# Language-routed LoRA adapters, polynomial terms and two gated feed-forward blocks

A Trainium2 kernel in raw Bass, and a series of changes to it. Each change is traced through the code, then its result is given.

The kernel processes 1024 tokens as two halves of 512 columns. The feed-forward weights stream in pieces through four slots of `raw`; the scalar engine copies each piece to a high part, and the vector engine subtracts to form the low part, which lets the tensor engine multiply with split operands. Most gate and up chunks use seven block products (`p1` to `p7`) over six PSUM banks, and the second weight set is first merged with an update that the tensor engine computes and the vector engine adds in place. The sync queue loads the weight pieces and stores the outputs, and the GpSimd queue loads the adapters and the small tables. Everything is ordered by counting semaphores such as `w_ready`, `hi_w`, `merged` and `half_read`, whose thresholds are computed from piece and chunk numbers.

## The inputs

The reference program's inputs, by name, type and shape:

~~~text
x: float32 [8, 128, 512]
itok_B_0_7: int32 [8]
itok_B_0_23: int32 [8]
L0_cond_W: float32 [512, 512]
L0_cond_Wr: float32 [8, 512]
L0_cond_A: float32 [8, 16, 512]
L0_cond_B: float32 [8, 512, 16]
L0_attn_up_w: float32 [128, 512]
L0_attn_gate_w: float32 [128, 512]
L0_attn_local_point: float32 [128]
L0_attn_local_approx_output: float32 [512, 128]
L0_attn_fuse_weight: float32 [512, 128, 6]
L0_attn_discount_factor: float32 [6]
L0_attn_ffn_gate_w: float32 [1248, 512]
L0_attn_ffn_up_w: float32 [1248, 512]
L0_attn_ffn_down_w: float32 [512, 1248]
L0_cond2_W: float32 [512, 512]
L0_cond2_b: float32 [512]
L0_cond2_lora_As: float32 [32, 512, 16]
L0_cond2_lora_Bs: float32 [32, 16, 512]
L0_ffn_w1: float32 [1376, 512]
L0_ffn_w3: float32 [1376, 512]
L0_ffn_w2: float32 [512, 1376]
L0_ffn_lora_A1: float32 [16, 512]
L0_ffn_lora_B1: float32 [1376, 16]
L0_ffn_lora_A3: float32 [16, 512]
L0_ffn_lora_B3: float32 [1376, 16]
L0_ffn_lora_A2: float32 [16, 1376]
L0_ffn_lora_B2: float32 [512, 16]
~~~

## The kernel

This version passes the check below. Parts that the changes do not touch are left out, as marked.

~~~python
from contextlib import ExitStack
import concourse.bass as bass
from concourse import mybir
ALU = mybir.AluOpType
ACT = mybir.ActivationFunctionType
AX = mybir.AxisListType
F32 = mybir.dt.float32
F32R = mybir.dt.float32r
I32 = mybir.dt.int32
BF16 = mybir.dt.bfloat16
P = 128
BATCH, SEQ, D = 8, 128, 512
TOKENS = BATCH * SEQ
HALVES = 2
N = TOKENS // HALVES
TILES = N // P
KC = D // P
EXPERTS, RANK = 8, 16
SLOTS = 32
ORDERS = 6
THD = 2.5
F1, F2 = 1248, 1376
C1, C2 = -(-F1 // P), -(-F2 // P)
SCALING = 2.0
LANG_BIAS = 5.0
BIG = 3.0e38
P_CW = 0
P_CA = P_CW + KC
P_CB = P_CA + 1
P_UP = P_CB + 1
P_GATE = P_UP + 1
P_AP = P_GATE + 1
P_FFN = P_AP + 1 + ORDERS
PHASES = (((0, 5), (5, 5)), ((0, 6), (6, 5)))
CLASSIC = (0, 2)
RING = 4
WARM = 39
KS = 96
LO_A = slice(64, 96)
LO_B = slice(32, 64)
SU_LOADS = 6
S2_B = 3 * D
KB = TILES * RANK
TOP, BOTTOM = slice(0, KB), slice(KB, 2 * KB)
S_WR = 0
S_LP = S_WR + KC * EXPERTS
S_B2 = S_LP + 1
S_DISC = S_B2 + KC
S_REV = S_DISC + ORDERS
S_IOTA = S_REV + EXPERTS
S_MASK = S_IOTA + EXPERTS
S_ID = S_MASK + TILES
S_COLS = S_ID + P
FIRST = ([("x", 0, 0), ("w", 0, 0)] + [("x", 0, c) for c in range(1, KC)]
         + [("w", 0, 1), ("x", 1, 0), ("x", 1, 1), ("w", 0, 2), ("x", 1, 2), ("x", 1, 3), ("w", 0, 3)])
OUTPUTS = ([(0, c, slice(0, N), KC + c) for c in range(KC)] + [(1, c, slice(0, N), c) for c in range(KC - 1)]
           + [(1, KC - 1, slice(0, N // 2), KC - 1), (1, KC - 1, slice(N // 2, N), KC)])
SLOT = [p % RING for p in range(P_FFN)]
P_CHUNK, P_HALF, P_FULL = ([], []), [], []
for _s in range(2):
    for _ph, (_c0, _n) in enumerate(PHASES[_s]):
        for _i in range(_n):
            P_CHUNK[_s].append(len(SLOT))
            SLOT += [0, 1] if _i % 2 == 0 else [3, 2]
        if _ph == 0:
            P_HALF.append(len(SLOT))
            SLOT += [2, 3, 2, 3, 2] if _s == 0 else [0, 1, 2, 3, 2, 3]
        else:
            P_FULL.append(len(SLOT))
            SLOT += [2, 3, 0, 1, 2]
    if _s == 0:
        P_S13 = len(SLOT)
        P_S2 = P_S13 + 1
        P_W2 = P_S2 + 4
        SLOT += [3, 0, 1, 2, 3, 0, 1, 2, 3]
PIECES = len(SLOT)
PLANE = 7 * 256
# ... lines 78 to 81 left out
RAWS = {"A11": (0, 2816), "A21": (256, 2560), "A12": (512, 2304), "A22": (768, 2048)}
SUMS = {"S1": 1024, "S2": 1280, "S3": 1536, "S4": 1792}
OPERAND = {"A11": (0, 1536), "A12": (256, 1280), "A22": (512, 1024),
# ... lines 85 to 87 left out
BANK_A, BANK_B, BANK_C, BANK_E = (2, 4), (3, 5), 1, 0
PASS = ((0, 2, 3, 1), (0, 4, 5, 1))
def x_count(h, c):
    return KC * h + c + 1
def place(s, c):
    for ph, (c0, n) in enumerate(PHASES[s]):
        if c0 <= c < c0 + n:
            return ph, c - c0, n
def build(nc, x, ids_b, slot_ids, small, pieces, lora_a, lora_b, stk_up, out):
    with ExitStack() as ctx:
        def sb(name, shape, dt=F32):
            return ctx.enter_context(nc.sbuf_tensor(name, shape, dt))
        def sem(name):
            return ctx.enter_context(nc.semaphore(name))
        AT = 16512
        SLOT_BYTES = 2 * N * 4
        HT_AT, G_AT = AT, AT + 14 * SLOT_BYTES
        sb("arena", [P, 26 * SLOT_BYTES // 4])
        HT = nc.alloc_sbuf_tensor_at("HT", [P, 7, 2, 2, N], F32R, offset=HT_AT)
        G = nc.alloc_sbuf_tensor_at("G", [P, 12, 2, N], F32R, offset=G_AT)
        HF = nc.alloc_sbuf_tensor_at("HF", [P, HALVES, KC, N], F32, offset=HT_AT + T2 * 2 * SLOT_BYTES)
        HF2 = [nc.alloc_sbuf_tensor_at(f"HF2{g}", [P, 2, N], F32, offset=G_AT + g * SLOT_BYTES) for g in (5, 7, 9, 11)]
        X = sb("X", [P, HALVES, KC, N])
        WU = sb("WU", [P, 2, 2, PLANE], F32R)
        DW = sb("DW", [P, 2, 2, N], F32R)
        raw = sb("raw", [P, 6, N])
        T = sb("T", [P, 8, N])
        ga_raw = sb("ga_raw", [P, BATCH * KC * RANK])
        S13 = sb("S13", [KS, D], F32R)
        S2 = sb("S2", [KS, 4 * D], F32R)
        SU = sb("SU", [KS, 4 * P], F32R)
        su_raw = sb("su_raw", [KS, 4 * P])
        WR = sb("WR", [P, KC, 2, EXPERTS], F32R)
        sm = sb("sm", [P, S_COLS])
        idb = sb("idb", [P, BATCH], I32)
        idf = sb("idf", [P, BATCH])
        slot_i = sb("slot_i", [1, BATCH], I32)
        slot_f = sb("slot_f", [1, 3, BATCH])
        slot_ok = sb("slot_ok", [1, BATCH], I32)
        warm = sb("warm", [P, P], BF16)
        unused = sb("unused", [P, 1])
        coef = sb("coef", [P, ORDERS])
        lang = sb("lang", [P, BATCH, EXPERTS])
        lg = sb("lg", [P, BATCH, EXPERTS])
        lg2 = sb("lg2", [P, BATCH, EXPERTS])
        eq = sb("eq", [P, 2, BATCH, EXPERTS])
        one1 = sb("one1", [P, BATCH, EXPERTS])
        one2 = sb("one2", [P, BATCH, EXPERTS])
        col = sb("col", [P, 8, BATCH])
        PS = ctx.enter_context(nc.psum_tensor("PS", [P, 8, N], F32))
        PB = [PS[:, i, :] for i in range(8)]
        raw_flat = raw[:].rearrange("p a n -> p (a n)")
        wu_flat = WU[:].rearrange("p a b n -> p (a b n)")
        def wu_at(k):
            return wu_flat[:, k:k + 2 * N].rearrange("p (b n) -> p b n", b=2)
        XS = [[HT[:, T2 + k // 2, k % 2] for k in range(KC)], [G[:, KC + k] for k in range(KC)]]
        CW = [G[:, k] for k in range(KC)]
        CA, CB, UPW, GATEW = G[:, 8], G[:, 9], DW[:, 0], DW[:, 1]
        GATED = [G[:, 10], G[:, 11]]
        APW = [wu_at(2 * N * m) for m in range(ORDERS + 1)]
        TERM = [[G[:, 2 * m + h] if m < ORDERS else DW[:, h] for m in range(ORDERS + 1)] for h in range(HALVES)]
        H = [[HT[:, (B11, B21)[c // 2], c % 2] for c in range(KC)], [HT[:, (B12, B22)[c // 2], c % 2] for c in range(KC)]]
# ... lines 150 to 153 left out
        MASKED = [wu_at(0), wu_at(2 * N)]
        gb_raw = T[:, 6:8, :]
        LT = T[0:2 * EXPERTS, 6:8, :]
        HFQ = [{B11: HF[:, 0, 0:2], B21: HF[:, 0, 2:4], B12: HF[:, 1, 0:2], B22: HF[:, 1, 2:4]},
               {B11: HF2[0][:], B21: HF2[1][:], B12: HF2[2][:], B22: HF2[3][:]}]
        LOGITS, LOWB, GATEST = (0, 2), (1, 6), (2, 0)
        LOGITST = LOGITS[0]
        BASE1 = ((3, 7, 4, 5), (0, 1, 2, 3))
        UPB, GATEB = (4, 6), (5, 7)
        APB = ((0, 1, 2, 3), (4, 5, 6, 7))
        CLASSB = (((0, 1), (2, 3)), ((4, 5), (0, 1)))
        DOWNB = ((4, 5, 6, 7), (0, 1, 2, 3))
        LOW2B = (4, 1)
        MERGEB = (6, 7, 6, 7, 0)
        BASE2 = ((5, 6, 7, 0), (2, 3, 4, 5))
        x_in = [[sem(f"x_in{h}{c}") for c in range(KC)] for h in range(HALVES)]
        small_in = sem("small_in")
        ids_in = sem("ids_in")
        slots_in = sem("slots_in")
        raw_in = [sem(f"raw_in{s}") for s in range(RING)]
# ... lines 174 to 242 left out
        def f32(ap):
            return ap.bitcast(F32)
        def raw_slot(p):
            k = (0, 1, 4, 5)[SLOT[p]]
            return raw[:, k, :]
        def raw_count(p):
            return 16 * SLOT[:p + 1].count(SLOT[p])
        def before_in_slot(p):
            return max(q for q in range(p) if SLOT[q] == SLOT[p])
        def term_count(h, m):
            return 2 * (m - 1) + h + 1
        def split_count(h, m):
            return 2 * h + m + 1 if m < 2 else 2 * m + h + 1
        def a2_part(h, part):
            return A2S[:, h, :].rearrange("p (k a b r) -> p k a b r", k=KC, a=2, b=TILES)[:, :, part]
        def a2_raw(h):
            return (ga_raw[:, h * KC * KB:(h + 1) * KC * KB]
                    .rearrange("p (b k r) -> p k b r", k=KC, b=TILES))
        def fast(s, c):
            return c if s == 0 else C1 + c - CLASSIC[1]
        def unit(s, c):
            return C1 * s + c
        def merge_of(c):
            return c if c < 6 else 12 + (c - 6)
        MERGE_HALF, MERGE_FULL = 6, 17
        def par(s, c):
            return place(s, c)[1] % 2
        def wu_set(s, c):
            return (par(s, c) + s) % 2
        def wu_prior(s, c):
            ph, i, _ = place(s, c)
            return c - 2 if i >= 2 or place(s, c - 1)[1] % 2 == 1 else (c - 1 if i == 0 else c - 3)
        def g_pair(s, c, part):
            i = place(s, c)[1]
            return G[:, 2 * i:2 * i + 2, part, :]
        def g_of(s, c, h):
            return G[:, 2 * place(s, c)[1] + h]
        def full_w(s, j):
            return DW[:, j] if j < 2 else wu_at(2 * PLANE * (1 - s) + 2 * N * (j - 2))
        block = ctx.enter_context(nc.Block())
        @block.sync
        def _(sp):
            for kind, h, c in FIRST:
                if kind == "x":
                    sp.dma_start(X[:, h, c, :], x[h, c]).then_inc(x_in[h][c], 16)
                else:
                    sp.dma_start(raw_slot(P_CW + c), pieces[P_CW + c]).then_inc(raw_in[SLOT[P_CW + c]], 16)
            for p in range(RING, PIECES):
                sp.wait_ge(w_ready, before_in_slot(p) + 1)
                sp.dma_start(raw_slot(p), pieces[p]).then_inc(raw_in[SLOT[p]], 16)
            for n, (h, c, cols, _) in enumerate(OUTPUTS):
                sp.wait_ge(out_ready, n + 1)
                sp.dma_start(out[h, c, :, cols], X[:, h, c, cols]).then_inc(out_done, 16)
            sp.wait_ge(out_done, 16 * len(OUTPUTS))
        @block.gpsimd
        def _(pool):
            pool.dma_start(sm[:], small).then_inc(small_in, 16)
            pool.dma_start(idb[:], ids_b).then_inc(ids_in, 16)
            pool.dma_start(slot_i[:], slot_ids).then_inc(slots_in, 16)
            pool.wait_ge(slots_ok, 1)
            for b in range(BATCH):
                s = pool.value_load(slot_ok[0:1, b:b + 1], min_val=0, max_val=SLOTS - 1)
                pool.dma_start(ga_raw[:, b * KC * RANK:(b + 1) * KC * RANK], lora_a[s]).then_inc(lora_a_in, 16)
            pool.dma_start(su_raw[:], stk_up[0]).then_inc(su_in, 16)
            pool.wait_ge(t_ready, 4)
            for b in range(BATCH):
                s = pool.value_load(slot_ok[0:1, b:b + 1], min_val=0, max_val=SLOTS - 1)
                for row in (b % TILES * RANK, KB + b % TILES * RANK):
                    pool.dma_start(gb_raw[row:row + RANK, b // TILES, :], lora_b[s]).then_inc(lora_b_in, 16)
            for q in range(1, SU_LOADS):
                pool.wait_ge(su_ready, q)
                pool.dma_start(su_raw[:], stk_up[q]).then_inc(su_in, 16)
        @block.scalar
        def _(act):
            def copy(o, i):
                return nc.scalar.activation(o, i, ACT.Copy)
            def x_hi(h, c):
                act.wait_ge(x_in[h][c], 16)
                copy(XS[h][c][:, 0, :], X[:, h, c, :]).then_inc(hi_x, 1)
            def w_hi(p, dst):
                act.wait_ge(raw_in[SLOT[p]], raw_count(p))
                copy(dst[:, 0, :], raw_slot(p)).then_inc(hi_w, 1)
            def gate_low(h):
                act.wait_ge(low_mul, h + 1)
                copy(GATED[h][:, 0, :], T[:, 2 + h, :]).then_inc(hi_low, 1)
            def base_hi(h, c):
# ... lines 329 to 332 left out
                hi.then_inc(hi_base, 1)
            act.wait_ge(warm_ready, 1)
            nc.scalar.activation(unused[:], warm[:, 0:1], ACT.Exp)
            for kind, h, c in FIRST:
# ... lines 337 to 340 left out
                else:
# ... lines 342 to 344 left out
                    act.wait_ge(small_in, 16)
                    copy(WR[:, :, 0, :], sm[:, S_WR:S_WR + KC * EXPERTS].rearrange("p (k e) -> p k e", k=KC)).then_inc(hi_wr, 1)
            w_hi(P_CA, CA)
            w_hi(P_CB, CB)
# ... lines 349 to 364 left out
            for m in range(ORDERS + 1):
                p = P_AP + m
                act.wait_ge(raw_in[SLOT[p]], raw_count(p))
                scale = coef[:, m - 1:m] if m else 1.0
                nc.scalar.activation(APW[m][:, 0, :], raw_slot(p), ACT.Copy, scale=scale).then_inc(hi_w, 1)
# ... lines 370 to 385 left out
            for m in range(2, ORDERS + 1):
                for h in range(HALVES):
                    term_hi(h, m)
            def t_hi(op, src, made, count):
                act.wait_ge(t_made, made)
                copy(HT[:, op, :, 0, :], src).then_inc(hi_t, 1)
            def part1_hi(s, c, free, n):
                act.wait_ge(free, n)
                p = P_CHUNK[s][c]
                if s == 0:
                    act.wait_ge(raw_in[SLOT[p]], raw_count(p))
                else:
                    act.wait_ge(merged, merge_of(c) + 1)
                k = par(s, c)
                copy(WU[:, wu_set(s, c), 0, PART1[k]], raw_flat[:, RAW1[k]]).then_inc(hi_w, 1)
            def part2_hi(s, c, free, n):
                act.wait_ge(free, n)
                act.wait_ge(sums_done, fast(s, c) + 1)
                k = par(s, c)
                copy(WU[:, wu_set(s, c), 0, PART2[k]], raw_flat[:, RAW2[k]]).then_inc(hi_w, 1)
            def half_hi(s, q):
                if s == 1 and q == 4:
                    act.wait_ge(pass_done, 12)
                elif q >= 2:
                    act.wait_ge(half_read, (0, 4)[s] + q - (2 if q == 5 and s else 1))
                p = P_HALF[s] + q
                if s == 0:
                    act.wait_ge(raw_in[SLOT[p]], raw_count(p))
                else:
                    act.wait_ge(merged, MERGE_HALF + q + 1)
                copy(DW[:, q % 2, 0, :], raw_slot(p)).then_inc(hi_w, 1)
            def full_hi(s, j):
                if j == 0:
                    act.wait_ge(pass_done, 8 * s + 8)
                if j == 2:
                    act.wait_ge(p4_done, fast(s, (8, 9)[s]) + 1)
                p = P_FULL[s] + j
                if s == 0:
                    act.wait_ge(raw_in[SLOT[p]], raw_count(p))
                else:
                    act.wait_ge(merged, MERGE_FULL + j + 1)
                copy(full_w(s, j)[:, 0, :], raw_slot(p)).then_inc(hi_w, 1)
            def copy_ab(s, c, free, n):
# ... lines 429 to 432 left out
            def copy_bc(s, c, free, n):
                act.wait_ge(free, n)
                act.wait_ge(p6_done, fast(s, c) + 1)
                copy(PB[BANK_C], PB[BANK_B[par(s, c)]]).then_inc(copied_bc, 1)
            def copy_e(s, c):
                if fast(s, c):
                    act.wait_ge(added_d, fast(s, c))
                act.wait_ge(p5_done, fast(s, c) + 1)
                copy(T[:, 4, :], PB[BANK_E]).then_inc(copied_e, 1)
            def silu_of(s, c, h, done, n, bank):
                act.wait_ge(done, n)
                if unit(s, c):
                    act.wait_ge(g_mul[h], unit(s, c))
                nc.scalar.activation(T[:, h, :], PB[bank], ACT.Silu).then_inc(silu[h], 1)
            def fast_silu(s, c, h):
                k = par(s, c)
                silu_of(s, c, h, (p2_done, p3_done)[h], fast(s, c) + 1, (BANK_A, BANK_B)[h][k])
            def g_hi(s, c):
                for h in range(HALVES):
                    act.wait_ge(g_mul[h], unit(s, c) + 1)
                copy(g_pair(s, c, 0), T[:, 2:4, :]).then_inc(hi_g, 1)
            def steady(s, c):
                part1_hi(s, c + 1, p4_done, fast(s, wu_prior(s, c + 1)) + 1)
                copy_bc(s, c, g_mul[0], unit(s, c))
                g_hi(s, c - 1)
                copy_e(s, c)
                part2_hi(s, c + 1, p4_done, fast(s, wu_prior(s, c + 1)) + 1)
                fast_silu(s, c, 0)
                copy_ab(s, c + 1, silu[1], unit(s, c - 1) + 1)
                fast_silu(s, c, 1)
            def su_hi(q):
                act.wait_ge(su_in, 16 * (q + 1))
                if q:
                    act.wait_ge(merge_done, merge_of(2 * q - 1) + 1)
                copy(SU[:], su_raw[:]).then_inc(hi_su, 1)
            act.wait_ge(upgate_done, 4)
            t_hi(T1, HFQ[0][B11], 1, 1)
# ... lines 470 to 481 left out
            fast_silu(0, 0, 0)
            copy_ab(0, 1, res_added, 6)
            fast_silu(0, 0, 1)
            for c in range(1, 4):
                steady(0, c)
            copy_bc(0, 4, g_mul[0], 4)
            g_hi(0, 3)
            copy_e(0, 4)
            half_hi(0, 0)
            fast_silu(0, 4, 0)
            half_hi(0, 1)
            fast_silu(0, 4, 1)
            g_hi(0, 4)
            half_hi(0, 2)
            half_hi(0, 3)
# ... lines 497 to 504 left out
            fast_silu(0, 5, 0)
            copy_ab(0, 6, pass_added, 7)
            fast_silu(0, 5, 1)
            for c in range(6, 9):
                steady(0, c)
            copy_bc(0, 9, g_mul[0], 9)
            g_hi(0, 8)
            copy_e(0, 9)
            full_hi(0, 0)
            full_hi(0, 1)
            fast_silu(0, 9, 0)
            full_hi(0, 2)
            fast_silu(0, 9, 1)
            g_hi(0, 9)
            full_hi(0, 3)
            full_hi(0, 4)
            act.wait_ge(raw_in[SLOT[P_S13]], raw_count(P_S13))
            copy(S13[:], raw_slot(P_S13)[0:KS]).then_inc(hi_w, 1)
            for k in range(4):
                act.wait_ge(raw_in[SLOT[P_S2 + k]], raw_count(P_S2 + k))
                copy(S2[:, k * D:(k + 1) * D], raw_slot(P_S2 + k)[0:KS]).then_inc(hi_w, 1)
            def x1_hi(h):
                act.wait_ge(down1_done, KC * (h + 1))
# ... lines 528 to 555 left out
            def classic_silu(c, h):
                silu_of(1, c, h, classic_done, 4 * c + 2 * h + 1, CLASSB[c][h][0])
# ... lines 558 to 634 left out
        def _(dve):
# ... lines 636 to 640 left out
            V = nc.vector
            def lo(dst, full, hi):
                return V.tensor_tensor(dst, full, f32(hi), ALU.subtract)
            def x_lo(h, c):
                dve.wait_ge(hi_x, KC * h + c + 1)
                lo(XS[h][c][:, 1, :], X[:, h, c, :], XS[h][c][:, 0, :]).then_inc(x_ready, 1)
            def w_lo(p, dst):
                dve.wait_ge(hi_w, p + 1)
                lo(dst[:, 1, :], raw_slot(p), dst[:, 0, :]).then_inc(w_ready, 1)
            def small_col(a, n=1):
                return sm[:, a:a + n]
            full = [P, BATCH, EXPERTS]
            def over_e(ap):
                return ap.unsqueeze(2).to_broadcast(full)
# ... lines 655 to 689 left out
            def base_lo(h, c):
                dve.wait_ge(hi_base, KC * h + c + 1)
                lo(H[h][c][:, 1, :], PB[BASE1[h][c]][:], H[h][c][:, 0, :]).then_inc(base_ready, 1)
# ... lines 693 to 767 left out
            def t_add(dst, a, b):
                V.tensor_tensor(dst, a, b, ALU.subtract).then_inc(t_made, 1)
            def t_lo(op, src, n):
                dve.wait_ge(hi_t, n)
                lo(HT[:, op, :, 1, :], src, HT[:, op, :, 0, :]).then_inc(t_ready, 1)
            def raws(s, c, name):
                a = RAWS[name][par(s, c)]
                return raw_flat[:, a:a + 256]
            def sum_at(name):
                return raw_flat[:, SUMS[name]:SUMS[name] + 256]
            def sums(s, c):
                p = P_CHUNK[s][c]
                if s == 0:
                    for k in range(2):
                        dve.wait_ge(raw_in[SLOT[p + k]], raw_count(p + k))
                else:
                    dve.wait_ge(merged, merge_of(c) + 1)
                if fast(s, c):
                    prior = P_CHUNK[1][c - 1] if s and c > CLASSIC[1] else P_CHUNK[0][C1 - 1 if s else c - 1]
                    dve.wait_ge(w_ready, prior + 2)
                n = steps[0]
                V.tensor_tensor(sum_at("S1"), raws(s, c, "A21"), raws(s, c, "A22"), ALU.add).then_inc(dve_step, 1)
                V.tensor_tensor(sum_at("S3"), raws(s, c, "A11"), raws(s, c, "A21"), ALU.subtract).then_inc(dve_step, 1)
                dve.wait_ge(dve_step, n + 1)
                V.tensor_tensor(sum_at("S2"), sum_at("S1"), raws(s, c, "A11"), ALU.subtract).then_inc(dve_step, 1)
                dve.wait_ge(dve_step, n + 3)
                V.tensor_tensor(sum_at("S4"), raws(s, c, "A12"), sum_at("S2"), ALU.subtract).then_inc(sums_done, 1)
                steps[0] = n + 3
            def part1_lo(s, c):
                dve.wait_ge(hi_w, P_CHUNK[s][c] + 1)
                k, w = par(s, c), WU[:, wu_set(s, c)]
                lo(w[:, 1, PART1[k]], raw_flat[:, RAW1[k]], w[:, 0, PART1[k]]).then_inc(w_ready, 1)
            def part2_lo(s, c):
                dve.wait_ge(hi_w, P_CHUNK[s][c] + 2)
                k, w = par(s, c), WU[:, wu_set(s, c)]
                lo(w[:, 1, PART2[k]], raw_flat[:, RAW2[k]], w[:, 0, PART2[k]]).then_inc(w_ready, 1)
            def half_lo(s, q):
                w_lo(P_HALF[s] + q, DW[:, q % 2])
            def full_lo(s, j):
                w_lo(P_FULL[s] + j, full_w(s, j))
            def add_b(s, c):
                bank = PB[BANK_B[par(s, c)]]
                dve.wait_ge(copied_bc, fast(s, c) + 1)
                dve.wait_ge(copied_e, fast(s, c) + 1)
                V.tensor_tensor(bank, bank, T[:, 4, :], ALU.add).then_inc(added_b, 1)
            def add_d(s, c):
                dve.wait_ge(p7_done, fast(s, c) + 1)
                V.tensor_tensor(T[:, 5, :], PB[BANK_C], T[:, 4, :], ALU.add).then_inc(added_d, 1)
            def mul0(s, c):
                dve.wait_ge(p4_done, fast(s, c) + 1)
                dve.wait_ge(silu[0], unit(s, c) + 1)
                V.tensor_tensor(T[:, 2, :], PB[BANK_C], T[:, 0, :], ALU.mult).then_inc(g_mul[0], 1)
            def mul1(s, c):
                dve.wait_ge(added_d, fast(s, c) + 1)
                dve.wait_ge(silu[1], unit(s, c) + 1)
                V.tensor_tensor(T[:, 3, :], T[:, 5, :], T[:, 1, :], ALU.mult).then_inc(g_mul[1], 1)
            def g_lo(s, c):
                dve.wait_ge(hi_g, unit(s, c) + 1)
                lo(g_pair(s, c, 1), T[:, 2:4, :], g_pair(s, c, 0)).then_inc(g_ready, 1)
            def steady(s, c):
                mul0(s, c - 1)
                if s and c % 2 == 0:
                    su_lo(c // 2 + 1)
                sums(s, c + 1)
                part1_lo(s, c + 1)
                g_lo(s, c - 1)
                add_b(s, c)
                add_d(s, c)
                part2_lo(s, c + 1)
            def pass_add(s, ph):
                for n, bank in enumerate(PASS[ph]):
                    o, h = 2 * ph + n // 2, n % 2
                    dve.wait_ge(pass_done, 8 * s + 4 * ph + n + 1)
                    V.tensor_tensor(X[:, h, o, :], PB[bank], X[:, h, o, :], ALU.add).then_inc(pass_added, 1)
            def su_lo(q):
                dve.wait_ge(hi_su, q + 1)
                V.tensor_tensor(SU[LO_B], su_raw[LO_B], f32(SU[LO_B]), ALU.subtract).then_inc(su_ready, 1)
            def merge_chunk(c):
                p = P_CHUNK[1][c]
                for k in range(2):
                    dve.wait_ge(raw_in[SLOT[p + k]], raw_count(p + k))
                dve.wait_ge(merge_done, merge_of(c) + 1)
                at = 0 if par(1, c) == 0 else 2048
                dst = raw_flat[:, at:at + 2 * N]
                update = PS[:, 6:8, :].rearrange("p b n -> p (b n)")
                V.scalar_tensor_tensor(dst, update, SCALING, dst, ALU.mult, ALU.add).then_inc(merged, 1)
            def merge_piece(p, n, bank):
                dve.wait_ge(raw_in[SLOT[p]], raw_count(p))
                dve.wait_ge(merge_done, n + 1)
                V.scalar_tensor_tensor(raw_slot(p), PB[bank], SCALING, raw_slot(p), ALU.mult, ALU.add).then_inc(merged, 1)
            def merge_half(q):
                merge_piece(P_HALF[1] + q, MERGE_HALF + q, 7)
            def merge_full(j):
                merge_piece(P_FULL[1] + j, MERGE_FULL + j, MERGEB[j])
            for k in range(2):
                V.tensor_tensor(HF[:, 1, 2 * k:2 * k + 2, :], f32(HT[:, (B12, B22)[k], :, 0, :]),
                                f32(HT[:, (B12, B22)[k], :, 1, :]), ALU.add).then_inc(dve_step, 1)
            steps[0] += 2
            q1 = HFQ[0]
            dve.wait_ge(dve_step, steps[0])
# ... lines 868 to 881 left out
            for h in range(HALVES):
                for c in range(KC):
                    dve.wait_ge(approx_done, KC * h + c + 1)
                    V.tensor_tensor(X[:, h, c, :], PB[APB[h][c]][:], X[:, h, c, :], ALU.add).then_inc(res_added, 1)
            sums(0, 1)
            part1_lo(0, 1)
            add_b(0, 0)
            add_d(0, 0)
            part2_lo(0, 1)
            mul1(0, 0)
            for c in range(1, 4):
                steady(0, c)
                mul1(0, c)
            mul0(0, 3)
            g_lo(0, 3)
            add_b(0, 4)
            add_d(0, 4)
            half_lo(0, 0)
            half_lo(0, 1)
            mul1(0, 4)
            mul0(0, 4)
            g_lo(0, 4)
            half_lo(0, 2)
            half_lo(0, 3)
# ... lines 906 to 915 left out
            part2_lo(0, 6)
            mul1(0, 5)
            for c in range(6, 9):
                steady(0, c)
                mul1(0, c)
            mul0(0, 8)
            g_lo(0, 8)
            add_b(0, 9)
            add_d(0, 9)
            full_lo(0, 0)
            full_lo(0, 1)
            full_lo(0, 2)
            mul1(0, 9)
            mul0(0, 9)
            g_lo(0, 9)
            full_lo(0, 3)
            full_lo(0, 4)
            dve.wait_ge(hi_w, P_S13 + 1)
            V.tensor_tensor(S13[LO_A], raw_slot(P_S13)[LO_A], f32(S13[LO_A]), ALU.subtract).then_inc(w_ready, 1)
            for k in range(4):
                dve.wait_ge(hi_w, P_S2 + k + 1)
                rows, cols = LO_A if k < 3 else LO_B, slice(k * D, (k + 1) * D)
                V.tensor_tensor(S2[rows, cols], raw_slot(P_S2 + k)[rows], f32(S2[rows, cols]), ALU.subtract).then_inc(w_ready, 1)
            def x1(h):
                for c in range(KC):
                    dve.wait_ge(down1_done, KC * h + c + 1)
                    V.tensor_tensor(X[:, h, c, :], PB[DOWNB[h][c]][:], X[:, h, c, :], ALU.add).then_inc(x1_done, 1)
                for c in range(KC):
                    dve.wait_ge(hi_x1, KC * h + c + 1)
# ... lines 945 to 964 left out
            def base2_lo(h, c):
                dve.wait_ge(hi_base, KC * (HALVES + h) + c + 1)
                lo(H[h][c][:, 1, :], q2[((B11, B21), (B12, B22))[h][c // 2]][:, c % 2, :], H[h][c][:, 0, :]).then_inc(base_ready, 1)
# ... lines 968 to 973 left out
            def classic_mul(c, h):
                dve.wait_ge(classic_done, 4 * c + 2 * h + 2)
                dve.wait_ge(silu[h], unit(1, c) + 1)
                V.tensor_tensor(T[:, 2 + h, :], PB[CLASSB[c][h][1]], T[:, h, :], ALU.mult).then_inc(g_mul[h], 1)
            mask_low(0)
# ... lines 979 to 1007 left out
            classic_mul(1, 0)
            part2_lo(1, 2)
            merge_chunk(3)
            classic_mul(1, 1)
            dve.wait_ge(t_made, 8)
            t_lo(T4, q2[B21], 8)
            su_lo(2)
            sums(1, 3)
            part1_lo(1, 3)
            add_b(1, 2)
            add_d(1, 2)
            g_lo(1, 1)
            part2_lo(1, 3)
            merge_chunk(4)
            dve.wait_ge(g_ready, unit(1, 1) + 1)
            mul1(1, 2)
            for c in range(3, 5):
                steady(1, c)
                if c == 3:
                    merge_chunk(5)
                else:
                    merge_half(0)
                mul1(1, c)
            mul0(1, 4)
            half_lo(1, 0)
            g_lo(1, 4)
            add_b(1, 5)
            add_d(1, 5)
            merge_half(1)
            half_lo(1, 1)
            mul1(1, 5)
            mul0(1, 5)
            g_lo(1, 5)
            merge_half(2)
            half_lo(1, 2)
            merge_half(3)
            half_lo(1, 3)
            merge_half(4)
            pass_add(1, 0)
            half_lo(1, 4)
            merge_half(5)
            half_lo(1, 5)
            merge_chunk(6)
            sums(1, 6)
            part1_lo(1, 6)
# ... lines 1053 to 1063 left out
            for c in range(7, 10):
                steady(1, c)
                if c < 9:
                    merge_chunk(c + 2)
                else:
                    merge_full(0)
                    merge_full(1)
                mul1(1, c)
            mul0(1, 9)
            full_lo(1, 0)
            g_lo(1, 9)
            add_b(1, 10)
            add_d(1, 10)
            merge_full(2)
            full_lo(1, 1)
            merge_full(3)
            full_lo(1, 2)
            full_lo(1, 3)
            mul1(1, 10)
            mul0(1, 10)
            g_lo(1, 10)
            merge_full(4)
            full_lo(1, 4)
            for n, (h, c, cols, bank) in enumerate(OUTPUTS):
                dve.wait_ge(down2_done, n + 1)
                V.tensor_tensor(X[:, h, c, cols], PB[bank][:, cols], X[:, h, c, cols], ALU.add).then_inc(out_ready, 1)
        @block.tensor
        def _(pe):
            def product(o, w, xx, cols, start, stop):
                pe.matmul(o, w[:, 1, cols], xx[:, 0, :], start=start, stop=False)
                pe.matmul(o, w[:, 0, cols], xx[:, 1, :], start=False, stop=False)
                return pe.matmul(o, w[:, 0, cols], xx[:, 0, :], start=False, stop=stop)
            def chunk(k):
                return slice(k * P, (k + 1) * P)
            def logits(h, k):
# ... lines 1099 to 1107 left out
                if k == KC - 1:
                    mm.then_inc(logits_t_done, 1)
            def transpose_logits():
                for h in range(HALVES):
                    pe.wait_ge(logits_copied, HALVES)
                    for t in range(TILES):
                        a = (TILES * h + t) * 2 * EXPERTS
                        mm = pe.transpose(PB[LOGITST][:, a:a + 2 * EXPERTS], LT[:, h, chunk(t)],
                                          sm[0:2 * EXPERTS, S_ID:S_ID + 2 * EXPERTS])
                mm.then_inc(logits_done, 1)
            def low_rank(h, w, bank, ready, count, between=None):
                for k in range(KC):
                    if k == KC - 1 and between:
                        between()
                    pe.wait_ge(ready, count(h, k))
                    mm = product(PB[bank][:], w, XS[h][k], chunk(k), k == 0, k == KC - 1)
                mm.then_inc(low_done, 1)
# ... lines 1125 to 1200 left out
            def piece_ready(s, c, k):
                pe.wait_ge(w_ready, P_CHUNK[s][c] + k + 1)
# ... lines 1203 to 1210 left out
            def p1(s, c, free, n):
                piece_ready(s, c, 0)
                pe.wait_ge(free, n)
                fast_product(s, c, "A11", B11, PB[BANK_A[par(s, c)]], True).then_inc(p1_done, 1)
            def p5(s, c, free, n, t=0):
                piece_ready(s, c, 1)
                pe.wait_ge(free, n)
                if t:
                    pe.wait_ge(t_ready, t)
                fast_product(s, c, "S1", T1, PB[BANK_E], True).then_inc(p5_done, 1)
            def p6(s, c, t=0):
                piece_ready(s, c, 1)
                pe.wait_ge(copied_ab, fast(s, c) + 1)
                if t:
                    pe.wait_ge(t_ready, t)
                fast_product(s, c, "S2", T2, PB[BANK_B[par(s, c)]], False).then_inc(p6_done, 1)
            def p2(s, c):
                pe.wait_ge(copied_ab, fast(s, c) + 1)
                fast_product(s, c, "A12", B21, PB[BANK_A[par(s, c)]], False).then_inc(p2_done, 1)
# ... lines 1230 to 1234 left out
            def p3(s, c):
                pe.wait_ge(added_b, fast(s, c) + 1)
                fast_product(s, c, "S4", B22, PB[BANK_B[par(s, c)]], False).then_inc(p3_done, 1)
            def p4(s, c, t=0):
                pe.wait_ge(added_d, fast(s, c) + 1)
                if t:
                    pe.wait_ge(t_ready, t)
                fast_product(s, c, "A22", T4, PB[BANK_C], False).then_inc(p4_done, 1)
            def fast_chunk(s, c, after, e_free=None, next_free=None, t=(0, 0, 0, 0)):
                p6(s, c, t[1])
                p5(s, c, *(e_free or (copied_e, fast(s, c))), t=t[0])
                p2(s, c)
                p7(s, c, t[2])
                after()
                if next_free:
                    p1(s, c + 1, *next_free)
                p3(s, c)
                p4(s, c, t[3])
            def nothing():
                pass
            def half_step(s, n, ready=None):
                count = PHASES[s][0][1]
                ph, j = n // count, n % count
                pe.wait_ge(w_ready, P_HALF[s] + n // 2 + 1)
                pe.wait_ge(g_ready, unit(s, j) + 1)
                for k, bank in enumerate(PASS[ph]):
                    if j == 0:
                        pe.wait_ge(*ready[k])
                    a = n % 2 * 2 * P + k // 2 * P
                    mm = product(PB[bank], DW[:, n // 2 % 2], g_of(s, j, k % 2), slice(a, a + P), j == 0, j == count - 1)
                    if j == count - 1:
                        mm.then_inc(pass_done, 1)
                if n % 2 and j != count - 1:
                    mm.then_inc(half_read, 1)
            def down(s, h, j, done):
                c0, n = PHASES[s][1]
                pe.wait_ge(w_ready, P_FULL[s] + j + 1)
                pe.wait_ge(g_ready, unit(s, c0 + j) + 1)
                for o in range(KC):
                    mm = product(PB[DOWNB[h][o]], full_w(s, j), g_of(s, c0 + j, h), chunk(o), j == 0, j == n - 1)
                    if j == n - 1:
                        mm.then_inc(done, 1)
            def merge_mm(c):
                even = par(1, c) == 0
                pe.wait_ge(su_ready, c // 2 + 1)
                for d in range(KC):
                    bank = PB[6 + (d // 2 if even else 1 - d // 2)].rearrange("p (k a n) -> p a k n", k=2, a=2)[:, d % 2]
                    mm = pe.matmul(bank, S13[:, chunk(d)], SU[:, c % 2 * 2 * P:(c % 2 + 1) * 2 * P], start=True, stop=True)
                mm.then_inc(merge_done, 1)
            def merge_up(c):
                if c:
                    pe.wait_ge(merged, merge_of(c))
                merge_mm(c)
            def merge_half(q):
                pe.wait_ge(merged, MERGE_HALF + q)
                for k in range(2):
                    n = 2 * q + k
                    ph, j = n // 6, n % 6
                    mm = pe.matmul(PB[7][:, k * 256:(k + 1) * 256], S2[:, chunk(j)],
                                   S2[:, S2_B + ph * 256:S2_B + (ph + 1) * 256], start=True, stop=True)
                mm.then_inc(merge_done, 1)
            def merge_full(j):
                pe.wait_ge(merged, MERGE_FULL + max(j - 1, 0))
                if MERGEB[j] == BANK_E:
                    pe.wait_ge(copied_e, fast(1, 10) + 1)
                pe.matmul(PB[MERGEB[j]], S2[:, chunk(6 + j)], S2[:, S2_B:S2_B + D], start=True, stop=True).then_inc(merge_done, 1)
            p1(0, 0, res_added, 3)
            p5(0, 0, res_added, 1, t=1)
            p6(0, 0, 3)
            p2(0, 0)
            p7(0, 0, 4)
            p1(0, 1, res_added, 5)
# ... lines 1307 to 1324 left out
            def low_rank2(h):
                bank = PB[LOW2B[h]]
                pe.wait_ge(lora_ready, h + 1)
                for k in range(KC):
# ... lines 1329 to 1334 left out
                    if k == 0:
                        pe.matmul(bank[TOP, :], both[:, TOP], XS2[h][k][:, 1, :], start=False, stop=False,
                                  skip_group_check=True)
                mm.then_inc(low_done, 1)
            def add_low2(h):
                pe.wait_ge(low_ready, HALVES + h + 1)
                pe.wait_ge(stacked_low, h + 1)
                for o in range(KC):
                    pe.matmul(PB[BASE2[h][o]][:], B2S[:, h, 1, chunk(o)], MASKED[h][:, 1, :], start=False, stop=False)
                    pe.matmul(PB[BASE2[h][o]][:], B2S[:, h, 0, chunk(o)], MASKED[h][:, 0, :], start=False,
                              stop=True).then_inc(base_done, 1)
            pe.wait_ge(x1_done, 1)
            low_rank2(0)
# ... lines 1348 to 1361 left out
            def classic(c, h, k, free, n):
                piece_ready(1, c, 1)
                pe.wait_ge(free, n)
                w = WU[:, wu_set(1, c)]
                for d in range(KC):
                    if c == 0 and k == 0:
                        pe.wait_ge(base_ready, (HALVES + h) * KC + d + 1)
                    a = 2 * (d // 2) + k
                    a = (a if par(1, c) == 0 else 3 - a) * 256 + d % 2 * P
                    mm = product(PB[CLASSB[c][h][k]], w, H[h][d], slice(a, a + P), d == 0, d == KC - 1)
                mm.then_inc(classic_done, 1)
            classic(0, 0, 0, base_ready, HALVES * KC + 4)
            classic(0, 0, 1, low_mul, HALVES + 2)
            classic(0, 1, 0, base_ready, 3 * KC + 1)
            merge_up(2)
            classic(0, 1, 1, base_ready, 3 * KC + 2)
            classic(1, 0, 0, base_ready, 3 * KC + 3)
            classic(1, 0, 1, base_ready, 3 * KC + 4)
            merge_up(3)
            classic(1, 1, 0, silu[0], unit(1, 0) + 1)
            p1(1, 2, silu[1], unit(1, 0) + 1)
# ... lines 1383 to 1389 left out
            last = unit(1, 5) + 1
            ready = [[(copied_e, fast(1, 5) + 1), (silu[0], last - 1), (silu[1], last - 1), (g_mul[0], last)],
                     [(pass_added, 8 + 1), (silu[0], last), (silu[1], last), (pass_added, 8 + 4)]]
            for n in range(12):
                if n in (2, 4, 6):
                    merge_half(2 + n // 2)
                if n == 7:
                    merge_up(6)
                if n == 9:
                    merge_up(7)
                if n == 11:
                    p1(1, 6, pass_added, 8 + 2)
                half_step(1, n, ready[n // 6])
            fast_chunk(1, 6, lambda: merge_up(8), (pass_added, 8 + 5), (pass_added, 8 + 6))
            for c in range(7, 9):
                fast_chunk(1, c, lambda: merge_up(c + 2), next_free=(silu[0], unit(1, c - 1) + 1))
            def merge_two(j):
                merge_full(j)
                merge_full(j + 1)
            fast_chunk(1, 9, lambda: merge_two(0), next_free=(silu[0], unit(1, 8) + 1))
            fast_chunk(1, 10, lambda: merge_two(2))
            merge_full(4)
            pe.wait_ge(merged, MERGE_FULL + 4)
            for j in range(5):
                down(1, 0, j, down2_done)
            for h, o, cols, bank in OUTPUTS[KC:]:
                if bank >= KC:
                    pe.wait_ge(out_ready, 1)
                for j in range(5):
                    mm = product(PB[bank][:, cols], full_w(1, j), g_of(1, 6 + j, h)[:, :, cols], chunk(o), j == 0, j == 4)
                mm.then_inc(down2_done, 1)
def kernel(**inputs):
    import numpy as np
# ... lines 1423 to 1425 left out
    def by_chunk(w):
        return w.T.reshape(-1, P, w.shape[0]).transpose(1, 0, 2)
    def padded(w, rows):
        return np.concatenate([w, np.zeros((rows - w.shape[0],) + w.shape[1:], w.dtype)])
    def wide(w):
        return np.concatenate([w, np.zeros((w.shape[0], D - w.shape[1]), w.dtype)], axis=1)
# ... lines 1432 to 1492 left out
    for name, v in arrays.items():
        v = np.ascontiguousarray(v)
        given[f"in_{name}"] = v
        args.append(nc.dram_tensor(f"in_{name}", v.shape, mybir.dt.from_np(v.dtype), kind="ExternalInput").ap())
    args.append(nc.dram_tensor("out_x", (HALVES, KC, P, N), F32, kind="ExternalOutput").ap())
# ... lines 1498 to 1501 left out
~~~

## The check

Each version is built for the chip and then run in the instruction-level simulator with its race detector on. The run must end, and the outputs must be finite and agree with the reference within bounds. A version can fail by a data race (a PSUM bank conflict among them), a semaphore race, a deadlock, NaN or inf, wrong values, a read of memory that it has not written, or a refusal by the build. The simulator fills memory that was never written with NaN and refuses most reads of bytes that still belong to an earlier tile.

## Change 1, to the kernel above

~~~diff
--- before.py
+++ after.py
@@ -1071,13 +1071,14 @@
                 mul1(1, c)
             mul0(1, 9)
             full_lo(1, 0)
+            merge_full(1)
+            full_lo(1, 1)
             g_lo(1, 9)
+            merge_full(2)
             add_b(1, 10)
+            full_lo(1, 2)
+            merge_full(3)
             add_d(1, 10)
-            merge_full(2)
-            full_lo(1, 1)
-            merge_full(3)
-            full_lo(1, 2)
             full_lo(1, 3)
             mul1(1, 10)
             mul0(1, 10)
@@ -1264,8 +1265,12 @@
                     mm = product(PB[bank], DW[:, n // 2 % 2], g_of(s, j, k % 2), slice(a, a + P), j == 0, j == count - 1)
                     if j == count - 1:
                         mm.then_inc(pass_done, 1)
-                if n % 2 and j != count - 1:
-                    mm.then_inc(half_read, 1)
+                if n % 2:
+                    if j == count - 1:
+                        pe.wait_ge(pass_done, 8 * s + 4 * ph + 4)
+                        pe.nop().then_inc(half_read, 1)
+                    else:
+                        mm.then_inc(half_read, 1)
             def down(s, h, j, done):
                 c0, n = PHASES[s][1]
                 pe.wait_ge(w_ready, P_FULL[s] + j + 1)
@@ -1295,9 +1300,10 @@
                 mm.then_inc(merge_done, 1)
             def merge_full(j):
                 pe.wait_ge(merged, MERGE_FULL + max(j - 1, 0))
-                if MERGEB[j] == BANK_E:
+                bank = (6, 7, 6, 7, 0)[j]
+                if bank == BANK_E:
                     pe.wait_ge(copied_e, fast(1, 10) + 1)
-                pe.matmul(PB[MERGEB[j]], S2[:, chunk(6 + j)], S2[:, S2_B:S2_B + D], start=True, stop=True).then_inc(merge_done, 1)
+                pe.matmul(PB[bank], S2[:, chunk(6 + j)], S2[:, S2_B:S2_B + D], start=True, stop=True).then_inc(merge_done, 1)
             p1(0, 0, res_added, 3)
             p5(0, 0, res_added, 1, t=1)
             p6(0, 0, 3)
~~~

The change reorders the tail `merge_full`, `full_lo`, `g_lo` and add calls on the vector engine, adds a `merge_full(1)` there, makes an odd `half_step` that ends a phase increment `half_read` too, and inlines the bank tuple. Two things are to be checked: whether each `half_read` threshold in `half_hi` still means its `DW` half has been read, and whether each piece's update is merged exactly once.

`half_step` now increments `half_read` at every odd step. The first weight set has ten steps, so steps 1, 3, 5, 7 and 9 bring the count to 5, where it used to stop at 4. `half_hi` still adds `(0, 4)[s]`, so `half_hi(1, 2)` waits for 4 + 2 - 1 = 5. Step 9 of the first set already satisfies that; the second set's first half is finished only at count 6, in `half_step(1, 1)`.

`half_hi(1, 2)` copies into `DW[:, 0, 0, :]`, which the matmuls of `half_step(1, 0)` and `half_step(1, 1)` read. Its other wait is `merged` at 9, and the first merge product in the loop of half steps is `merge_half(3)`, so that count depends on none of those reads. The copy overwrites weights still in use.

In the tail, `merge_full(1)` stands in the `c == 9` branch and again after `full_lo(1, 0)`, so that piece is merged twice. This is a second fault, but it comes after the half phase, so the `DW` conflict is met first.

Verdict: it fails with a data race.

Result: the version failed with a data race.

~~~text
RaceCondition: Single-core race (core 0)
WRITE(DW) without proper synchronization with prior op READ(DW) which is PE instruction #1519, but this WRITE is only synchronized with PE instructions through #1513.
Prior Instruction I-4187 :  PE Matmult out=[dt.float32@PS_set+1024:[[4096, 128], [1, 512]]] in=[dt.float32r@G_50_set+1024:[[12288, 128], [1, 512]], dt.float32r@DW_set:[[2048, 128], [1, 128]]] start_tensor_calc=False stop_tensor_calc=False tile_size=(128, 128) tile_position=(0, 0) 
Current Instruction I-1119 : ACT Activation wait:S[merged]>=9 out=[dt.float32r@DW_set:[[2048, 128], [1, 512]]] in=[dt.float32@raw_set+2048:[[3072, 128], [1, 512]], 0, 1, 0] func=ActivationFunctionType.Copy  update:S[hi_w]++1
~~~

## Change 2, to the kernel above

~~~diff
--- before.py
+++ after.py
@@ -113,21 +113,21 @@
         raw = sb("raw", [P, 6, N])
         T = sb("T", [P, 8, N])
         ga_raw = sb("ga_raw", [P, BATCH * KC * RANK])
-        S13 = sb("S13", [KS, D], F32R)
-        S2 = sb("S2", [KS, 4 * D], F32R)
-        SU = sb("SU", [KS, 4 * P], F32R)
-        su_raw = sb("su_raw", [KS, 4 * P])
-        WR = sb("WR", [P, KC, 2, EXPERTS], F32R)
         sm = sb("sm", [P, S_COLS])
         idb = sb("idb", [P, BATCH], I32)
         idf = sb("idf", [P, BATCH])
         slot_i = sb("slot_i", [1, BATCH], I32)
         slot_f = sb("slot_f", [1, 3, BATCH])
         slot_ok = sb("slot_ok", [1, BATCH], I32)
+        WR = sb("WR", [P, KC, 2, EXPERTS], F32R)
         warm = sb("warm", [P, P], BF16)
         unused = sb("unused", [P, 1])
         coef = sb("coef", [P, ORDERS])
         lang = sb("lang", [P, BATCH, EXPERTS])
+        S13 = sb("S13", [KS, D], F32R)
+        S2 = sb("S2", [KS, 4 * D], F32R)
+        SU = sb("SU", [KS, 4 * P], F32R)
+        su_raw = sb("su_raw", [KS, 4 * P])
         lg = sb("lg", [P, BATCH, EXPERTS])
         lg2 = sb("lg2", [P, BATCH, EXPERTS])
         eq = sb("eq", [P, 2, BATCH, EXPERTS])
@@ -404,10 +404,8 @@
                 k = par(s, c)
                 copy(WU[:, wu_set(s, c), 0, PART2[k]], raw_flat[:, RAW2[k]]).then_inc(hi_w, 1)
             def half_hi(s, q):
-                if s == 1 and q == 4:
-                    act.wait_ge(pass_done, 12)
-                elif q >= 2:
-                    act.wait_ge(half_read, (0, 4)[s] + q - (2 if q == 5 and s else 1))
+                if q >= 2:
+                    act.wait_ge(half_read, (0, 5)[s] + q - 1)
                 p = P_HALF[s] + q
                 if s == 0:
                     act.wait_ge(raw_in[SLOT[p]], raw_count(p))
@@ -416,7 +414,7 @@
                 copy(DW[:, q % 2, 0, :], raw_slot(p)).then_inc(hi_w, 1)
             def full_hi(s, j):
                 if j == 0:
-                    act.wait_ge(pass_done, 8 * s + 8)
+                    act.wait_ge(half_read, (5, 11)[s])
                 if j == 2:
                     act.wait_ge(p4_done, fast(s, (8, 9)[s]) + 1)
                 p = P_FULL[s] + j
@@ -485,9 +483,9 @@
             for c in range(1, 4):
                 steady(0, c)
             copy_bc(0, 4, g_mul[0], 4)
+            half_hi(0, 0)
             g_hi(0, 3)
             copy_e(0, 4)
-            half_hi(0, 0)
             fast_silu(0, 4, 0)
             half_hi(0, 1)
             fast_silu(0, 4, 1)
@@ -508,9 +506,9 @@
             for c in range(6, 9):
                 steady(0, c)
             copy_bc(0, 9, g_mul[0], 9)
+            full_hi(0, 0)
             g_hi(0, 8)
             copy_e(0, 9)
-            full_hi(0, 0)
             full_hi(0, 1)
             fast_silu(0, 9, 0)
             full_hi(0, 2)
@@ -893,10 +891,10 @@
                 steady(0, c)
                 mul1(0, c)
             mul0(0, 3)
+            half_lo(0, 0)
             g_lo(0, 3)
             add_b(0, 4)
             add_d(0, 4)
-            half_lo(0, 0)
             half_lo(0, 1)
             mul1(0, 4)
             mul0(0, 4)
@@ -919,11 +917,11 @@
                 steady(0, c)
                 mul1(0, c)
             mul0(0, 8)
+            full_lo(0, 0)
             g_lo(0, 8)
             add_b(0, 9)
+            full_lo(0, 1)
             add_d(0, 9)
-            full_lo(0, 0)
-            full_lo(0, 1)
             full_lo(0, 2)
             mul1(0, 9)
             mul0(0, 9)
@@ -1011,15 +1009,14 @@
             classic_mul(1, 1)
             dve.wait_ge(t_made, 8)
             t_lo(T4, q2[B21], 8)
+            g_lo(1, 1)
             su_lo(2)
             sums(1, 3)
             part1_lo(1, 3)
             add_b(1, 2)
             add_d(1, 2)
-            g_lo(1, 1)
             part2_lo(1, 3)
             merge_chunk(4)
-            dve.wait_ge(g_ready, unit(1, 1) + 1)
             mul1(1, 2)
             for c in range(3, 5):
                 steady(1, c)
@@ -1032,8 +1029,8 @@
             half_lo(1, 0)
             g_lo(1, 4)
             add_b(1, 5)
+            merge_half(1)
             add_d(1, 5)
-            merge_half(1)
             half_lo(1, 1)
             mul1(1, 5)
             mul0(1, 5)
@@ -1073,9 +1070,9 @@
             full_lo(1, 0)
             g_lo(1, 9)
             add_b(1, 10)
-            add_d(1, 10)
             merge_full(2)
             full_lo(1, 1)
+            add_d(1, 10)
             merge_full(3)
             full_lo(1, 2)
             full_lo(1, 3)
@@ -1264,8 +1261,12 @@
                     mm = product(PB[bank], DW[:, n // 2 % 2], g_of(s, j, k % 2), slice(a, a + P), j == 0, j == count - 1)
                     if j == count - 1:
                         mm.then_inc(pass_done, 1)
-                if n % 2 and j != count - 1:
-                    mm.then_inc(half_read, 1)
+                if n % 2:
+                    if j == count - 1:
+                        pe.wait_ge(pass_done, 8 * s + 4 * ph + 4)
+                        pe.nop().then_inc(half_read, 1)
+                    else:
+                        mm.then_inc(half_read, 1)
             def down(s, h, j, done):
                 c0, n = PHASES[s][1]
                 pe.wait_ge(w_ready, P_FULL[s] + j + 1)
~~~

The change moves several SBUF allocations, makes `half_hi` and `full_hi` wait on `half_read` with a `nop` increment after an odd step that closes a phase, and reorders copies and subtractions. Two things are to be checked: whether every `half_read` threshold is reached only after the matmuls reading that `DW` half finish, and whether `g_lo(1, 1)` has read `T[:, 2:4, :]` before `mul1(1, 2)` writes there.

`half_read` rises once per finished half: steps 1, 3, 5, 7, 9 of the first set give counts 1 to 5, and the odd steps 1 to 11 of the second give 6 to 11. `half_hi(0, q)` waits for `q - 1` and `half_hi(1, q)` for `q + 4`, in each case the count of half `q - 2`, the previous user of `DW[:, q % 2]`. `full_hi` waits for 5 or 11, every half of its set. An ordinary increment rides on the step's last matmul. The closing `nop` follows a wait for `pass_done` at 8, 12 or 16, raised by the phase's four final matmuls. The PSUM page of the Trainium skill states that matmuls complete in program order, so each count means finished reads.

`g_lo(1, 1)` reads `T[:, 2:4, :]` and `mul1(1, 2)` writes `T[:, 3, :]`. `g_lo(1, 1)` now precedes `add_d(1, 2)`, which raises `added_d` to 11, and `mul1(1, 2)` waits for `fast(1, 2) + 1`, also 11. The same page gives the vector engine a strict FIFO queue, so the read is over before the write.

Verdict: it passes the check.

Result: the version passed the check.

## Change 3, on top of change 2

~~~diff
--- before.py
+++ after.py
@@ -1410,7 +1410,6 @@
             fast_chunk(1, 9, lambda: merge_two(0), next_free=(silu[0], unit(1, 8) + 1))
             fast_chunk(1, 10, lambda: merge_two(2))
             merge_full(4)
-            pe.wait_ge(merged, MERGE_FULL + 4)
             for j in range(5):
                 down(1, 0, j, down2_done)
             for h, o, cols, bank in OUTPUTS[KC:]:
~~~

The change removes the tensor engine's wait for `merged` to reach `MERGE_FULL + 4` before the `down(1, 0, j, down2_done)` loop. Two things are to be checked: whether the vector engine's `merge_full(3)` has finished reading bank 7 before `down` writes it, and whether the waits on `w_ready` and `g_ready` inside `down` cover every operand it reads.

`DOWNB[0]` is `(4, 5, 6, 7)`, so the fourth product of `down(1, 0, 0, down2_done)` writes bank 7. By `MERGEB = (6, 7, 6, 7, 0)`, the last merge to read bank 7 is `merge_full(3)`, which raises `merged` from 20 to 21. The tensor engine's last waits before the loop are `added_d` in `p4(1, 10)`, then `merged` at 20 and `copied_e` at 19 in `merge_full(4)`. The vector order is `merge_full(2)`, `full_lo(1, 1)`, `add_d(1, 10)`, `merge_full(3)`. Count 20 belongs to `merge_full(2)`, and `added_d` ends one operation short of the read.

Inside `down`, `w_ready` at `P_FULL[1] + 1` comes from `full_lo(1, 0)`, and `g_ready` at 17 from `g_lo(1, 6)`. They cover the weights and gate values that the product reads. Both precede `merge_full(3)` and say nothing about bank 7.

The fourth product therefore starts on bank 7 with nothing ordering it against `merge_full(3)`. The PSUM page of the Trainium skill states that the hardware does not arbitrate such a pair, so the merged weights can be corrupted.

Verdict: it fails with a data race.

Result: the version failed with a data race.

~~~text
PsumBankConflict: PSUM bank conflict (core 0): PE WRITE(PS) and the earlier DVE READ(PS) both use PSUM bank 7, partitions 0-31, and nothing orders them: the earlier instruction is DVE instruction #439 and engine PE is only synchronized with DVE instructions through #438. Two engines may not access one 2048-byte PSUM bank within the same 32-partition quadrant at the same time, reads included and whether or not their bytes overlap (here partitions 0-127 on DVE and 0-127 on PE): the bank is one single-ported RAM per partition and the hardware does not arbitrate. On trn2 the NEFF runs to completion and NRT reports TRAINIUM_NC_ERROR_TYPE_PSUM_COLLISION (NRT_EXEC_COMPLETED_WITH_ERR, code 1004), a colliding read can return corrupted data and a colliding Activation or DVE write is mostly dropped; measured for every pairing of a PE write, an Activation read or write and a DVE read or write in one block, clean across quadrants and across banks. Order the two with a semaphore wait, or put them on different banks. (neuron-cc's scheduler fences such pairs, in a pass concourse does not run; Tile serializes the accesses to each PSUM bank.)
[cut]
~~~

## Change 4, on top of change 2

~~~diff
--- before.py
+++ after.py
@@ -64,7 +64,7 @@
             SLOT += [0, 1] if _i % 2 == 0 else [3, 2]
         if _ph == 0:
             P_HALF.append(len(SLOT))
-            SLOT += [2, 3, 2, 3, 2] if _s == 0 else [0, 1, 2, 3, 2, 3]
+            SLOT += [2, 3, 0, 1, 2] if _s == 0 else [0, 1, 2, 3, 2, 3]
         else:
             P_FULL.append(len(SLOT))
             SLOT += [2, 3, 0, 1, 2]
~~~

The change loads the third and fourth half pieces of the first weight set into slots 0 and 1 instead of 2 and 3. Two things are to be checked: whether the `w_ready` wait before each load means chunk 4's data in slots 0 and 1 has been read, and whether `sums(0, 5)` can get its pieces, in a load order that never blocks, with matching `raw_in` counts.

`P_HALF[0]` is 25, so pieces 27 and 28 move to slots 0 and 1, last filled by chunk 4's pieces 23 and 24. The sync queue waits for `w_ready` at 24 and 25. Slot 0 holds `A11` and `A21`. In `sums(0, 4)` the `S4` step starts only once `dve_step` shows `S1`, `S2` and `S3` finished, which are all the sums that read slot 0. `p1` uses `A11` behind `piece_ready(s, c, 0)`, so its split belongs to part 1, and `part1_lo(0, 4)` raises 24. Slot 1 holds `A12` and `A22`; 25 comes from `part2_lo(0, 4)`, behind `part2_hi` and its `sums_done` wait.

Pieces 29, 30 and 31 now wait for 26, 28 and 29. The last two come from `half_lo(0, 2)` and `half_lo(0, 3)`. The vector engine issues both before `sums(0, 5)`, since the last sums ahead of them are `sums(0, 4)` in `steady(0, 3)`. They need pieces 27 and 28, already issued, and `half_read` at 1 and 2. `raw_count` is computed from `SLOT`, so pieces 30 and 31 expect 144, the ninth load of each slot.

Verdict: it passes the check.

Result: the version passed the check.
